# A change to a kernel

A Trainium2 kernel in raw Bass. Each change is traced through the code before it is run; then its result is given, and at the end why.

## The inputs

From the reference program:

~~~python
kernel_name = 'mk_vit_tower_cls_d1_tok_img1024_r4_9cdd1b'
~~~

The reference program's inputs, by name, type and shape:

~~~text
x: float32 [64, 3, 96, 96]
cls_tok: float32 [1, 1, 256]
L0_tok_pixel_masks: float32 [4, 1, 168, 168]
L0_tok_conv_w: float32 [256, 3, 14, 14]
L0_tok_class_emb: float32 [256]
L0_tok_la_ln_q_g: float32 [256]
L0_tok_la_ln_q_b: float32 [256]
L0_tok_la_wq: float32 [256, 256]
L0_tok_la_ln_kv_g: float32 [256]
L0_tok_la_ln_kv_b: float32 [256]
L0_tok_la_wkv: float32 [256, 512]
L0_tok_la_proj_w: float32 [256, 256]
L0_tok_la_proj_b: float32 [256]
L0_tok_ga_ln_q_g: float32 [256]
L0_tok_ga_ln_q_b: float32 [256]
L0_tok_ga_wq: float32 [256, 256]
L0_tok_ga_ln_kv_g: float32 [256]
L0_tok_ga_ln_kv_b: float32 [256]
L0_tok_ga_wkv: float32 [256, 512]
L0_tok_ga_proj_w: float32 [256, 256]
L0_tok_ga_proj_b: float32 [256]
L0_tok_mod_w: float32 [256, 256]
L0_tok_mod_b: float32 [256]
L0_attn_Wq: float32 [256, 128]
L0_attn_Wk: float32 [256, 32]
L0_attn_Wv: float32 [256, 64]
L0_attn_Wp: float32 [256, 256]
L0_attn_bp: float32 [256]
L0_ffn_gate_w: float32 [256, 8]
L0_ffn_gate_up_w: float32 [8, 256, 1024]
L0_ffn_down_w: float32 [8, 512, 256]
~~~

## The kernel

This version passes the check below. Parts that the changes do not touch are left out, as marked.

~~~python
from contextlib import ExitStack
import numpy as np
import concourse.bass as bass
import concourse.mybir as mybir
from concourse.alu_op_type import AluOpType as ALU
F32 = mybir.dt.float32
F32R = mybir.dt.float32r
ACT = mybir.ActivationFunctionType
AX = mybir.AxisListType
P = 128
B = 64
PATCH, GRID = 14, 6
KC = 3 * PATCH * PATCH
KCH = [(k * P, min(P, KC - k * P)) for k in range(-(-KC // P))]
C = 256
CC = C // P
NW = 9
TILES = 2 * NW
GT = 3
GROUPS = TILES // GT
HL, DL = 8, 32
T = 6
H, DQ, DV, KG = 16, 8, 16, 4
HS = H // 2
QW, KW, VW = H * DQ, KG * DQ, KG * DV
E, F = 8, 512
FQ = F // P
RT = 3
ROWS = RT * P
EPS = 1e-5
HI, LO = 0, 1
PRODUCTS = [(HI, HI), (HI, LO), (LO, HI)]
# ... lines 33 to 38 stand in the diff
    at, out = 0, {}
    for name, width in items:
# ... lines 41 to 43 left out
TOK_W, TOK_N = columns([
    ("wkv", CC * 2 * C), ("wq", CC * C), ("kv_g", CC), ("kv_b", CC), ("q_g", CC), ("q_b", CC),
    ("gq_g", CC), ("gq_b", CC), ("gkv_g", CC), ("gkv_b", CC), ("proj", CC * C), ("gwq", CC * C),
    ("gwkT", CC * C), ("gwv", CC * C), ("gproj", CC * C), ("mod", CC * C)])
ATT_W, ATT_N = columns([("qkv", CC * (QW + KW + VW)), ("wp", CC * C), ("gate", CC * E)])
CON_W, CON_N = columns([("ident", P), ("alibi", T * T * HS), ("headmask", CC * HL), ("expand", C),
                        ("earlier", E * E), ("later", E * E)])
# ... lines 51 to 67 stand in the diff
def tower_kernel(nc, xa, xb, conv_w, tok_w, att_w, consts, biases, rows, ffn_w, out):
    ctx = ExitStack()
    with ctx:
        def sb(name, shape, dt=F32):
            return ctx.enter_context(nc.sbuf_tensor(name, shape, dt))
        def sem(name):
            return ctx.enter_context(nc.semaphore(name))
# ... lines 75 to 78 left out
        con = sb("con", [P, CON_N])
        bias = sb("bias", [P, BIAS_N])
        base = sb("base", [P, C])
        gpb = sb("gpb", [P, C])
        crow = sb("crow", [1, C])
        pe_rows = sb("pe_rows", [P, 2, NW, C])
        stats = sb("stats", [P, GT, 6])
        mv = sb("mv", [P, len(LNS), GT, 2])
        veps = sb("veps", [P, len(LNS), GT])
        rstd = sb("rstd", [P, len(LNS), GT])
        mhalf = sb("mhalf", [P, GT])
        one = sb("one", [1, 1])
        normed = sb("normed", [P, 2, GT, C])
# ... lines 92 to 102 stand in the diff
        aggT = sb("aggT", [P, CC, P])
        lo = sb("lo", [P, 2, C])
# ... lines 105 to 108 left out
        clsT = sb("clsT", [P, CC])
# ... lines 110 to 129 left out
        def carve(space, *shapes):
            at, views = 0, []
            for shape in shapes:
                n = int(np.prod(shape))
                v, at = space[:, at:at + n], at + n
                names = "abcd"[:len(shape)]
# ... lines 136 to 142 stand in the diff
        ffn_raw = raw[:, :].rearrange("p (s n) -> p s n", s=2)
        a_raw = ffn_raw[:, :, 0:FQ * FFN_A].rearrange("p s (q n) -> p s q n", q=FQ)
        b_raw = ffn_raw[:, :, FQ * FFN_A:].rearrange("p s (q n) -> p s q n", q=FQ)
        xs, cws, lns, wkvs = carve(split[:, :], (2, 2, len(KCH) * GT * P), (2, len(KCH), C),
                                   (2, 2, CC * GT * P), (2, CC * 2 * C))
        aws, bws, hids, ms = carve(split[:, :], (FQ, 2, FFN_A), (2, 2, FQ * FFN_B), (2, 2 * FQ, ROWS), (2, CC, ROWS))
        (hT,) = carve(tok[:, 0:CC * 3 * C], (CC, T, 2, B))
        (qk,) = carve(vprod[:, :, :].rearrange("p n c -> p (n c)"), (T, T, HS * DQ))
        pv_at = [i * (i + 1) // 2 for i in range(T + 1)]
        pv, gatt = carve(window[:, :], (pv_at[T], HS * DV), (4, B))
# ... lines 153 to 161 stand in the diff
        def w_tok(name, *dims):
            a, n = TOK_W[name]
            v = tok[:, a:a + n]
            return v.rearrange("p (c n) -> p c n", c=CC) if dims else v
        wq, proj = w_tok("wq", 1), w_tok("proj", 1)
        gwq, gwkT, gwv = w_tok("gwq", 1), w_tok("gwkT", 1), w_tok("gwv", 1)
        gproj, mod = w_tok("gproj", 1), w_tok("mod", 1)
# ... lines 169 to 175 left out
        ident = const("ident")
        def brow(name):
            a, n = BIAS_W[name]
            return bias[:, a:a + n]
        filled = [sem(f"filled{i}") for i in range(8)]
        drained = [sem(f"drained{i}") for i in range(8)]
        cw_hi, cw_split, wkv_hi, wkv_split = sem("cw_hi"), sem("cw_split"), sem("wkv_hi"), sem("wkv_split")
        x_hi, x_split = sem("x_hi"), sem("x_split")
        ln_full, ln_hi, ln_split = sem("ln_full"), sem("ln_hi"), sem("ln_split")
        gate_hi, gate_split, m_hi = sem("gate_hi"), sem("gate_split"), sem("m_hi")
        a_hi, a_split, b_hi, b_split = sem("a_hi"), sem("a_split"), sem("b_hi"), sem("b_split")
        hid_hi, hid_split, hid_zero = sem("hid_hi"), sem("hid_split"), sem("hid_zero")
        x_in = [sem(f"x_in{g}") for g in range(GROUPS)]
        cw_in, tok_in, att_in, con_in = sem("cw_in"), sem("tok_in"), sem("att_in"), sem("con_in")
        bias_in, ffn_in = sem("bias_in"), [sem(f"ffn_in{i}") for i in range(2)]
# ... lines 191 to 201 stand in the diff
        base_done, hb_done = sem("base_done"), sem("hb_done")
        att_step, aexp_done, ctx_done = sem("att_step"), sem("aexp_done"), sem("ctx_done")
        route_step, rexp_done = sem("route_step"), sem("rexp_done")
        gate_ready, up_ready, silu_done, hid_done = sem("gate_ready"), sem("up_ready"), sem("silu_done"), sem("hid_done")
        down_done, acc_done, out_done = sem("down_done"), sem("acc_done"), sem("out_done")
        def wait_free(eng, b, name):
            n = FILLS[b].index(name)
            if n:
                eng.wait_ge(drained[b], n)
        def wait_full(eng, b, name):
# ... lines 212 to 217 stand in the diff
            ap = ap.unsqueeze(axis)
            shape = list(ap.shape)
            shape[axis] = n
            return ap.broadcast_to(shape)
        block = ctx.enter_context(nc.Block())
        @block.sync
# ... lines 224 to 238 stand in the diff
            with sp.Fori(1, E // 2) as pair:
                for s in range(2):
                    sp.wait_ge(a_split, FQ * (2 * pair + s - 1))
                    sp.wait_ge(b_split, FQ * (2 * pair + s - 1))
                    sp.dma_start(ffn_raw[:, s, :], ffn_w[bass.ds(2 * pair + s, 1)].rearrange("o p n -> (o p) n")).then_inc(ffn_in[s], 16)
# ... lines 244 to 248 left out
            sp.dma_start(out[:, 0, :].unsqueeze(0), spread(acc[B - 1:B, 2, :], 1, B)).then_inc(out_done, 16)
            sp.dma_start(out[:, T - 1, :], acc[B:P, 2, :]).then_inc(out_done, 16)
            sp.wait_ge(out_done, 2 * RT * 16)
        @block.tensor
        def _(pe):
# ... lines 254 to 260 stand in the diff
                        a = (k * GT + j) * P
                        mm = pe.matmul(bank[b][:, 0:C], xs[0:n, g % 2, px, a:a + P], cws[0:n, pw, k, :],
                                       start=(k == 0 and m == 0), stop=(k == len(KCH) - 1 and m == 2))
                mm.then_inc(filled[b], 1)
            def turn(b, name, pieces):
                wait_free(pe, b, name)
                for n, piece in enumerate(pieces):
                    mm = pe.transpose(bank[b][:, n * P:(n + 1) * P], piece, ident)
                mm.then_inc(filled[b], 1)
            def turn_group(g):
                wait_normed(pe, f"conv{g}")
                for c in range(CC):
                    turn(2 + c, f"turn{g}", [normed[:, g % 2, j, c * P:(c + 1) * P] for j in range(GT)])
            def two_chunk(b, name, lhs, rhs):
                wait_free(pe, b, name)
                for c in range(CC):
                    mm = pe.matmul(bank[b][:, 0:C], lhs[:, c, :], rhs[:, c, :], start=(c == 0), stop=(c == CC - 1))
                mm.then_inc(filled[b], 1)
            def window_query_turn(wt):
                wait_normed(pe, f"red{wt}")
                turn(2, f"redT{wt}", [rednorm[:, wt, c * P:(c + 1) * P] for c in range(CC)])
            def window_query(wt):
                wait_copied(pe, 2, f"redT{wt}")
                two_chunk(3, f"q{wt}", redT, wq)
# ... lines 285 to 298 stand in the diff
                wait_free(pe, 3, "clsT")
                for c in range(CC):
                    mm = pe.matmul(bank[3][:, c:c + 1], crow[0:1, c * P:(c + 1) * P], one[0:1, 0:1], start=True, stop=True)
                mm.then_inc(filled[3], 1)
            def class_query():
                pe.wait_ge(cls_step, 1)
                wait_free(pe, 3, "gq")
                for m in range(CC):
                    for c in range(CC):
                        mm = pe.matmul(bank[3][:, m:m + 1], gwq[:, c, m * P:(m + 1) * P], clsT[:, c:c + 1],
                                       start=(c == 0), stop=(c == CC - 1))
                mm.then_inc(filled[3], 1)
            def class_keys():
                pe.wait_ge(cls_step, 2)
                wait_free(pe, 3, "u")
                for m in range(CC):
                    for c in range(CC):
                        mm = pe.matmul(bank[3][:, m * HL:(m + 1) * HL], gwkT[:, c, m * P:(m + 1) * P], gqblk[:, c, :],
# ... lines 317 to 324 stand in the diff
            def tail_lo(wt):
                wait_copied(pe, 1, f"proj{wt}")
                turn(0, f"lo{wt}", [lo[:, wt, c * P:(c + 1) * P] for c in range(CC)])
            def tail_mod(wt):
                wait_copied(pe, 0, f"lo{wt}")
                two_chunk(1, f"mod{wt}", loT, mod)
# ... lines 331 to 380 stand in the diff
            tail_proj(1)
            tail_lo(1)
# ... lines 383 to 387 left out
            for c in range(CC):
                mm = pe.matmul(bank[5][0:HL, 0:2 * P], u[:, c, :], poolT[:, c, :], start=(c == 0), stop=(c == CC - 1))
            mm.then_inc(filled[5], 1)
            wait_free(pe, 4, "gvT")
            for m in range(CC):
                for c in range(CC):
                    mm = pe.matmul(bank[4][:, m * 2 * P:(m + 1) * 2 * P], gwv[:, c, m * P:(m + 1) * P], poolT[:, c, :],
# ... lines 395 to 429 left out
            turn(5, "ctxT", [ctx6[:, t, :] for t in by_tile[0:4]])
            turn(6, "ctxT", [ctx6[:, t, :] for t in by_tile[4:T]])
# ... lines 432 to 492 left out
            for b in (4, 7):
                pe.wait_ge(drained[b], len(FILLS[b]))
            with pe.Fori(0, E // 2 - 1) as pair:
                expert_pair(pair, False)
# ... lines 497 to 503 stand in the diff
            act.dma_start(base[B:P, :], rows[2:3, :].broadcast_to([B, C])).then_inc(bias_in, 16)
            act.dma_start(gpb[B:P, :], rows[1:2, :].broadcast_to([B, C])).then_inc(bias_in, 16)
            def conv_copy(i):
                wait_full(act, i % 2, f"conv{i}")
                act.copy(pe_rows[:, i // NW, i % NW, :], bank[i % 2][:, 0:C]).then_inc(drained[i % 2], 1)
            def affine(dst, src, gain, shift, c):
# ... lines 510 to 515 stand in the diff
                n = 4 * GT * P
                rest = KCH[4][1]
                act.copy(xs[:, g % 2, HI, 0:n], x_raw[:, g % 2, 0:4, :].rearrange("p k n -> p (k n)"))
                act.copy(xs[0:rest, g % 2, HI, n:], x_raw[0:rest, g % 2, 4, :]).then_inc(x_hi, 1)
            def turned(g):
                if g >= 1:
# ... lines 522 to 528 stand in the diff
                    affine(lns[:, g % 2, HI, c * GT * P:(c + 1) * GT * P], bank[2 + c][:, 0:GT * P],
                           "kv_g", "kv_b", c).then_inc(drained[2 + c], 1)
            def two_pieces(b, name, dst, gain, shift):
                wait_full(act, b, name)
                affine(dst[:, 0, :], bank[b][:, 0:P], gain, shift, 0)
                affine(dst[:, 1, :], bank[b][:, P:2 * P], gain, shift, 1).then_inc(drained[b], 1)
# ... lines 535 to 602 stand in the diff
            wait_full(act, 4, "gvT")
            act.copy(gvT[:, :, :].rearrange("p c n -> p (c n)"), bank[4][:, :]).then_inc(drained[4], 1)
# ... lines 605 to 664 left out
        def _(pool):
            pool.wait_ge(init_done, 1)
            def reciprocal_root(name, n, parts=P):
# ... lines 668 to 693 stand in the diff
                                   bws[:, s, HI, q * C:(q + 1) * C].bitcast(F32), ALU.subtract).then_inc(b_split, 1)
            with pool.Fori(0, E // 2) as pair:
# ... lines 696 to 699 left out
        def _(dve):
            def moments(name, rows, parts=P):
                k = LNS.index(name)
                for j, r in enumerate(rows):
                    ins = dve.bn_stats(stats[0:parts, j, :], r)
                ins.then_inc(stats_done, 1)
                dve.wait_ge(stats_done, k + 1)
                for j in range(len(rows)):
                    ins = dve.bn_aggr(mv[0:parts, k, j, :], stats[0:parts, j, :])
                ins.then_inc(moments_done, 1)
                dve.wait_ge(moments_done, k + 1)
                dve.tensor_scalar(veps[0:parts, k, 0:len(rows)], mv[0:parts, k, 0:len(rows), 1], EPS, None,
                                  ALU.add).then_inc(veps_done, 1)
            def normalise(name, rows, outs, parts=P):
                k = LNS.index(name)
                dve.wait_ge(rstd_done, k + 1)
                for j, (r, o) in enumerate(zip(rows, outs)):
                    ins = dve.tensor_scalar(o, r, mv[0:parts, k, j, 0:1], rstd[0:parts, k, j:j + 1], ALU.subtract, ALU.mult)
                ins.then_inc(normed_done, 1)
# ... lines 719 to 721 left out
            def group_moments(g):
                for i in (GT * g + 1, GT * g + 2):
                    wait_copied(dve, i % 2, f"conv{i}")
                moments(f"conv{g}", group_rows(g))
            def group_normalise(g):
                if g >= 2:
# ... lines 728 to 773 stand in the diff
                dve.tensor_tensor(lo[:, wt, :], bank[1][:, 0:C], redb[:, wt, :], ALU.add).then_inc(drained[1], 1)
                wait_copied(dve, 1, f"proj{wt}")
                moments(f"pool{wt}", [lo[:, wt, :]])
# ... lines 777 to 785 left out
            dve.memset(mhalf[:, :], -0.5).then_inc(init_done, 1)
            dve.memset(one[:, :], 1.0).then_inc(init_done, 1)
            dve.memset(gaggT[:, :, :], 0.0).then_inc(init_done, 1)
            dve.memset(gpb[0:B, :], 0.0).then_inc(init_done, 1)
# ... lines 790 to 796 stand in the diff
                                  xs[0:rest, g % 2, HI, n:].bitcast(F32), ALU.subtract).then_inc(x_split, 1)
            def turned_lo(g):
                dve.wait_ge(ln_full, CC * (g + 1))
                for c in range(CC):
# ... lines 801 to 882 stand in the diff
                wait_full(dve, 1, f"in{j}")
                dve.tensor_copy(hT[:, 1, t0:t1 + 1:t1 - t0, :, :],
                                spread(bank[1][:, 0:P].rearrange("p (t b) -> p t b", t=2), 2, 2)).then_inc(drained[1], 1)
            gs = bank[5][0:HL, 0:2 * P]
# ... lines 887 to 1043 left out
    xa = np.ascontiguousarray(v[:4 * P].reshape(4, P, GROUPS, GT * P).transpose(2, 1, 0, 3)).reshape(GROUPS, P, 4 * GT * P)
    xb = np.ascontiguousarray(v[4 * P:].transpose(1, 0, 2))
# ... lines 1046 to 1066 left out
    con = np.zeros((P, CON_N), np.float32)
# ... lines 1068 to 1092 left out
~~~

## The check

Each version is built for the chip and then run in the instruction-level simulator with its race detector on. The run must end, and the outputs must be finite and agree with the reference within bounds. A version can fail by a data race, a semaphore race, a deadlock, NaN or inf, wrong values, a read of memory that it has not written, or a refusal by the build. The simulator fills memory that was never written with NaN and refuses most reads of bytes that still belong to an earlier tile.

## Change 1, to the kernel above

~~~diff
--- before.py
+++ after.py
@@ -33,6 +33,7 @@
 COL_TILES = (2, 0, 1)
 FIRST = B - 2
 NCOL = 3 * P - FIRST
+POOL_FROM = 3
 AHEAD_A, AHEAD_B = 3, 2
 TOKENS = [(1, 2), (3, 4), (0, 5)]
 def columns(items):
@@ -51,17 +52,18 @@
 BIAS_W, BIAS_N = columns([("proj_b", C), ("mod_b", C), ("bp", C)])
 FFN_A, FFN_B = CC * 2 * P, C
 FFN_N = FQ * (FFN_A + FFN_B)
-LNS = ["class", "conv0", "conv1", "conv2", "red0", "conv3", "conv4", "conv5", "red1",
+LNS = ["conv0", "conv1", "class", "conv2", "conv3", "conv4", "red0", "conv5", "red1",
        "pool0", "in0", "pool1", "in1", "in2", "mid"]
+KV_BANKS = 4
 FILLS = [
     [f"conv{i}" for i in range(0, TILES, 2)] + ["agg0", "lo0", "agg1", "lo1", "in0", "in1", "in2", "wp0"],
     [f"conv{i}" for i in range(1, TILES, 2)] + ["proj0", "mod0", "proj1", "mod1", "in0", "in1", "in2", "wp1"],
-    ["turn0", "turn1", "redT0", "turn2", "turn3", "turn4", "redT1", "turn5", "poolT0", "poolT1", "qkv0", "mid"],
-    ["turn0", "turn1", "q0", "turn2", "turn3", "clsT", "turn4", "gq", "q1", "turn5", "u", "qkv1", "mid"],
-    [f"k{i}" for i in range(0, TILES, 2)] + ["gvT", "qkv2", "router"],
-    [f"k{i}" for i in range(1, TILES, 2)] + ["gscore", "ctxT"],
-    [f"v{i}" for i in range(0, TILES, 2)] + ["grep", "ctxT"],
-    [f"v{i}" for i in range(1, TILES, 2)] + ["gproj", "wp2"],
+    ["turn0", "turn1", "turn2", "turn3", "redT0", "turn4", "turn5", "redT1", "poolT0", "poolT1", "qkv0", "mid"],
+    ["turn0", "turn1", "turn2", "clsT", "turn3", "gq", "q0", "turn4", "u", "turn5", "q1", "qkv1", "mid"],
+    [f"kv{i}" for i in range(0, TILES, KV_BANKS)] + ["gvT", "qkv2", "router"],
+    [f"kv{i}" for i in range(1, TILES, KV_BANKS)] + ["gscore", "ctxT"],
+    [f"kv{i}" for i in range(2, TILES, KV_BANKS)] + ["grep", "ctxT"],
+    [f"kv{i}" for i in range(3, TILES, KV_BANKS)] + ["gproj", "wp2"],
 ]
 SPLIT_N = max(2 * 2 * len(KCH) * GT * P + 2 * len(KCH) * C + 2 * 2 * CC * GT * P + 2 * CC * 2 * C,
               FQ * 2 * FFN_A + 2 * 2 * FQ * FFN_B + 2 * 2 * FQ * ROWS + 2 * CC * ROWS)
@@ -92,11 +94,12 @@
         lnf = sb("lnf", [P, CC, GT * P])
         window = sb("window", [P, 6 * 2 * C])
         redT = sb("redT", [P, CC, P])
-        kprod = sb("kprod", [P, NW, C])
-        v_rows = sb("v_rows", [P, 2, NW, C])
+        kv_rows = sb("kv_rows", [P, 3, NW, C])
+        keys = kv_rows[:, 0, :, :]
         sc = sb("sc", [P, 2, NW, HL])
         scs = sb("scs", [P, 2, NW, HL])
         pr = sb("pr", [P, 2, NW, HL])
+        pn = sb("pn", [P, 2, NW, HL])
         smx = sb("smx", [P, 2, HL])
         ssum = sb("ssum", [P, 2, HL])
         srec = sb("srec", [P, 2, HL])
@@ -136,7 +139,7 @@
                 views.append(v if len(shape) == 1 else v.rearrange(f"p ({' '.join(names)}) -> p {' '.join(names)}", **dict(zip(names, shape))))
             assert at <= space.shape[1]
             return views
-        red, redb, rednorm, q_rows, aggu, agg = carve(window[:, :], *[(2, C)] * 6)
+        red, redb, rednorm, q_rows, redsum = carve(window[:, :], *[(2, C)] * 5)
         vprod = sb("vprod", [P, NW, C])
         gsplit = sb("gsplit", [P, 2, CC, E], F32R)
         x_raw, cw_raw = carve(raw[:, :], (2, len(KCH), GT * P), (len(KCH), C))
@@ -153,9 +156,9 @@
         inn, hb, acc, midn, ctxT, h = carve(pe_rows[:, :, :, :].rearrange("p w n c -> p (w n c)"),
                                             (RT, C), (RT, C), (RT, C), (RT, C), (2, T, B), (RT, C))
         q6, k6, v6, s6, s6b, s6c, p6, ctxu, ctx6, gsub = carve(
-            v_rows[:, :, :, :].rearrange("p w n c -> p (w n c)"), (T, HS * DQ), (T, 2, KW), (T, 2, VW),
+            kv_rows[:, 1:3, :, :].rearrange("p w n c -> p (w n c)"), (T, HS * DQ), (T, 2, KW), (T, 2, VW),
             (T * T * HS,), (T, T, HS), (T, T, HS), (T, T, HS), (T, HS * DV), (T, HS * DV), (4, B))
-        gvT, gprod, ge, gt, ge2, gt2, both, gexp = carve(kprod[:, :, :].rearrange("p n c -> p (n c)"),
+        gvT, gprod, ge, gt, ge2, gt2, both, gexp = carve(keys.rearrange("p n c -> p (n c)"),
                                                    (CC, 2 * P), (CC, 2 * P), *[(RT, E, E)] * 5, (4, B))
         sg, hidf = carve(normed[:, :, :, :].rearrange("p s j c -> p (s j c)"), (2, NCOL), (2, NCOL))
         bank = [ctx.enter_context(nc.psum_tensor(f"bank{i}", [P, 512], F32)) for i in range(8)]
@@ -191,11 +194,15 @@
         init_done = sem("init_done")
         stats_done, moments_done, veps_done = sem("stats_done"), sem("moments_done"), sem("veps_done")
         rstd_done, normed_done = sem("rstd_done"), sem("normed_done")
-        red_sum, red_done, redb_done = sem("red_sum"), sem("red_done"), sem("redb_done")
-        agg_sum, max_done = sem("agg_sum"), sem("max_done")
+        red_done, redb_done = sem("red_done"), sem("redb_done")
+        max_done = sem("max_done")
+        x0_hi, x0_split = sem("x0_hi"), sem("x0_split")
+        x_lo_step = sem("x_lo_step")
+        x_split_pool = sem("x_split_pool")
+        sum_step = sem("sum_step")
+        vprod_done = sem("vprod_done")
         soft_step = sem("soft_step")
         exp_done = sem("exp_done")
-        agg_done = sem("agg_done")
         cls_step = sem("cls_step")
         cls_scaled = sem("cls_scaled")
         gexp_done, gstep = sem("gexp_done"), sem("gstep")
@@ -212,6 +219,13 @@
             eng.wait_ge(filled[b], FILLS[b].index(name) + 1)
         def wait_copied(eng, b, name):
             eng.wait_ge(drained[b], FILLS[b].index(name) + 1)
+        def wait_split(eng, g):
+            if g == 0:
+                eng.wait_ge(x0_split, GT)
+            elif g < POOL_FROM:
+                eng.wait_ge(x_split, g)
+            else:
+                eng.wait_ge(x_split_pool, g - POOL_FROM + 1)
         def wait_normed(eng, name):
             eng.wait_ge(normed_done, LNS.index(name) + 1)
         def spread(ap, axis, n):
@@ -224,15 +238,19 @@
         def _(sp):
             sp.dma_start(cw_raw[:, 0:4, :], conv_w[0:4 * P, :].rearrange("(k p) c -> p k c", p=P)).then_inc(cw_in, 16)
             sp.dma_start(cw_raw[0:KCH[4][1], 4, :], conv_w[4 * P:KC, :]).then_inc(cw_in, 16)
-            for g in range(GROUPS):
+            for g in range(1, GROUPS):
                 if g >= 2:
-                    sp.wait_ge(x_split, g - 1)
+                    wait_split(sp, g - 2)
                 sp.dma_start(x_raw[:, g % 2, 0:4, :], xa[g].rearrange("p (k n) -> p k n", k=4)).then_inc(x_in[g], 16)
                 sp.dma_start(x_raw[0:KCH[4][1], g % 2, 4, :], xb[g]).then_inc(x_in[g], 16)
                 if g == 1:
+                    sp.dma_start(con[:, :], consts).then_inc(con_in, 16)
+                if g == 2:
                     sp.dma_start(tok[:, :], tok_w).then_inc(tok_in, 16)
+                if g == 3:
                     sp.dma_start(att[:, :], att_w).then_inc(att_in, 16)
-            sp.wait_ge(x_split, GROUPS)
+            for g in (GROUPS - 2, GROUPS - 1):
+                wait_split(sp, g)
             sp.wait_ge(cw_split, 1)
             for e in range(2):
                 sp.dma_start(ffn_raw[:, e, :], ffn_w[e]).then_inc(ffn_in[e], 16)
@@ -254,7 +272,10 @@
             def conv(i):
                 b = i % 2
                 g, j = divmod(i, GT)
-                pe.wait_ge(x_split, g + 1)
+                if g == 0:
+                    pe.wait_ge(x0_split, j + 1)
+                else:
+                    wait_split(pe, g)
                 wait_free(pe, b, f"conv{i}")
                 for k, (_, n) in enumerate(KCH):
                     for m, (px, pw) in enumerate(PRODUCTS):
@@ -285,14 +306,14 @@
             def keys_values(i):
                 g, j = divmod(i, GT)
                 pe.wait_ge(ln_split, g + 1)
-                for half, b in ((0, 4 + i % 2), (1, 6 + i % 2)):
-                    wait_free(pe, b, f"{'kv'[half]}{i}")
-                    for c in range(CC):
-                        for m, (px, pw) in enumerate(PRODUCTS):
-                            a, aw = (c * GT + j) * P, (2 * c + half) * C
-                            mm = pe.matmul(bank[b][:, 0:C], lns[:, g % 2, px, a:a + P], wkvs[:, pw, aw:aw + C],
-                                           start=(c == 0 and m == 0), stop=(c == CC - 1 and m == 2))
-                    mm.then_inc(filled[b], 1)
+                b = 4 + i % KV_BANKS
+                wait_free(pe, b, f"kv{i}")
+                for c in range(CC):
+                    for m, (px, pw) in enumerate(PRODUCTS):
+                        a, aw = (c * GT + j) * P, 2 * c * C
+                        mm = pe.matmul(bank[b][:, :], lns[:, g % 2, px, a:a + P], wkvs[:, pw, aw:aw + 2 * C],
+                                       start=(c == 0 and m == 0), stop=(c == CC - 1 and m == 2))
+                mm.then_inc(filled[b], 1)
             def class_column():
                 wait_normed(pe, "class")
                 pe.wait_ge(init_done, 3)
@@ -317,8 +338,14 @@
                                        start=(c == 0), stop=(c == CC - 1))
                 mm.then_inc(filled[3], 1)
             def tail_agg(wt):
-                pe.wait_ge(agg_done, wt + 1)
-                turn(0, f"agg{wt}", [agg[:, wt, c * P:(c + 1) * P] for c in range(CC)])
+                wait_free(pe, 0, f"agg{wt}")
+                for c in range(CC):
+                    for n in range(NW):
+                        if c == 0 and n % 3 == 0:
+                            pe.wait_ge(vprod_done, 3 * wt + n // 3 + 1)
+                        mm = pe.matmul(bank[0][:, c * P:(c + 1) * P], vprod[:, n, c * P:(c + 1) * P], ident,
+                                       start=(n == 0), stop=(n == NW - 1))
+                mm.then_inc(filled[0], 1)
             def tail_proj(wt):
                 wait_copied(pe, 0, f"agg{wt}")
                 two_chunk(1, f"proj{wt}", aggT, proj)
@@ -331,50 +358,44 @@
             def tail_pool(wt):
                 wait_normed(pe, f"pool{wt}")
                 turn(2, f"poolT{wt}", [poolnorm[:, wt, c * P:(c + 1) * P] for c in range(CC)])
+            def conv_group(g):
+                for i in range(GT * g, GT * (g + 1)):
+                    conv(i)
+            def keys_values_group(g):
+                for i in range(GT * g, GT * (g + 1)):
+                    keys_values(i)
             pe.wait_ge(cw_split, 1)
-            for i in range(0, 6):
-                conv(i)
+            conv_group(0)
+            conv_group(1)
             pe.wait_ge(con_in, 32)
             turn_group(0)
-            for i in range(6, 9):
-                conv(i)
+            conv_group(2)
             turn_group(1)
-            for i in range(9, 12):
-                conv(i)
+            pe.wait_ge(wkv_split, 1)
+            keys_values_group(0)
+            conv_group(3)
+            turn_group(2)
+            class_column()
+            keys_values_group(1)
+            conv_group(4)
+            turn_group(3)
+            keys_values_group(2)
+            pe.wait_ge(tok_in, 16)
+            class_query()
             window_query_turn(0)
-            conv(12)
-            pe.wait_ge(tok_in, 16)
+            conv_group(5)
             window_query(0)
-            pe.wait_ge(wkv_split, 1)
-            for i in range(0, 3):
-                keys_values(i)
-            turn_group(2)
-            conv(13)
-            keys_values(3)
-            conv(14)
-            keys_values(4)
-            turn_group(3)
-            keys_values(5)
-            class_column()
-            for i in range(15, 18):
-                conv(i)
-                keys_values(i - 9)
             turn_group(4)
-            class_query()
+            keys_values_group(3)
+            class_keys()
+            turn_group(5)
             window_query_turn(1)
+            keys_values_group(4)
             window_query(1)
-            for i in range(9, 12):
-                keys_values(i)
-            turn_group(5)
-            class_keys()
-            for i in range(12, 15):
-                keys_values(i)
+            keys_values_group(5)
             tail_agg(0)
-            keys_values(15)
             tail_proj(0)
-            keys_values(16)
             tail_lo(0)
-            keys_values(17)
             tail_mod(0)
             tail_pool(0)
             tail_agg(1)
@@ -497,7 +518,8 @@
             expert_pair(E // 2 - 1, True)
         @block.scalar
         def _(act):
-            act.dma_start(con[:, :], consts).then_inc(con_in, 16)
+            act.dma_start(x_raw[:, 0, 0:4, :], xa[0].rearrange("p (k n) -> p k n", k=4)).then_inc(x_in[0], 16)
+            act.dma_start(x_raw[0:KCH[4][1], 0, 4, :], xb[0]).then_inc(x_in[0], 16)
             act.dma_start(crow[:, :], rows[2:3, :]).then_inc(con_in, 16)
             act.dma_start(bias[:, :], biases.broadcast_to([P, BIAS_N])).then_inc(bias_in, 16)
             act.dma_start(base[0:B, :], rows[0:1, :].broadcast_to([B, C])).then_inc(bias_in, 16)
@@ -510,6 +532,13 @@
                 return act.activation(dst, src, ACT.Identity, scale=w_tok(gain)[:, c:c + 1], bias=w_tok(shift)[:, c:c + 1])
             def patches_hi(g):
                 act.wait_ge(x_in[g], 32)
+                if g == 0:
+                    for j in range(GT):
+                        cols = slice(j * P, (j + 1) * P)
+                        dst = xs[:, 0, HI, :].rearrange("p (k n) -> p k n", k=len(KCH))
+                        act.copy(dst[:, 0:4, cols], x_raw[:, 0, 0:4, cols])
+                        act.copy(dst[0:KCH[4][1], 4, cols], x_raw[0:KCH[4][1], 0, 4, cols]).then_inc(x0_hi, 1)
+                    return
                 if g >= 2:
                     i = GT * (g - 1) - 1
                     wait_full(act, i % 2, f"conv{i}")
@@ -522,7 +551,7 @@
                     act.wait_ge(ln_split, g)
                 if g >= 2:
                     i = GT * (g - 1) - 1
-                    wait_full(act, 6 + i % 2, f"v{i}")
+                    wait_full(act, 4 + i % KV_BANKS, f"kv{i}")
                 for c in range(CC):
                     wait_full(act, 2 + c, f"turn{g}")
                     affine(lnf[:, c, :], bank[2 + c][:, 0:GT * P], "kv_g", "kv_b", c).then_inc(ln_full, 1)
@@ -535,68 +564,58 @@
             def query_copy(wt):
                 wait_full(act, 3, f"q{wt}")
                 act.copy(q_rows[:, wt, :], bank[3][:, 0:C]).then_inc(drained[3], 1)
-            def values_copy(i):
-                wait_full(act, 6 + i % 2, f"v{i}")
-                act.copy(v_rows[:, i // NW, i % NW, :], bank[6 + i % 2][:, 0:C]).then_inc(drained[6 + i % 2], 1)
+            def keys_values_copy(g):
+                for i in range(GT * g, GT * (g + 1)):
+                    wt, n = divmod(i, NW)
+                    b = 4 + i % KV_BANKS
+                    wait_full(act, b, f"kv{i}")
+                    if i == NW:
+                        act.wait_ge(soft_step, 2)
+                    act.copy(kv_rows[:, 0:wt + 2:wt + 1, n, :], bank[b][:, :].rearrange("p (k c) -> p k c", k=2)).then_inc(drained[b], 1)
+            def conv_copies(g):
+                for i in range(GT * g, GT * (g + 1)):
+                    conv_copy(i)
             def copy_pair(name, dst):
                 wait_full(act, 0, name)
                 act.copy(dst[:, :, :].rearrange("p c n -> p (c n)"), bank[0][:, 0:2 * P]).then_inc(drained[0], 1)
             def window_exp(wt):
-                act.wait_ge(soft_step, 6 * wt + 3)
+                act.wait_ge(soft_step, 7 * wt + 4)
                 act.activation(pr[:, wt, :, :], scs[:, wt, :, :], ACT.Exp, scale=C ** -0.5).then_inc(exp_done, 1)
-            act.wait_ge(cw_in, 32)
-            act.copy(cws[:, HI, 0:4, :], cw_raw[:, 0:4, :])
-            act.copy(cws[0:KCH[4][1], HI, 4, :], cw_raw[0:KCH[4][1], 4, :]).then_inc(cw_hi, 1)
             patches_hi(0)
             patches_hi(1)
-            for i in range(0, 3):
-                conv_copy(i)
+            conv_copies(0)
             patches_hi(2)
-            for i in range(3, 6):
-                conv_copy(i)
+            conv_copies(1)
             act.wait_ge(tok_in, 16)
             turned(0)
+            act.copy(wkvs[:, HI, :], w_tok("wkv")).then_inc(wkv_hi, 1)
             patches_hi(3)
-            act.copy(wkvs[:, HI, :], w_tok("wkv")).then_inc(wkv_hi, 1)
-            for i in range(6, 9):
-                conv_copy(i)
+            conv_copies(2)
             turned(1)
             patches_hi(4)
-            for i in range(9, 12):
-                conv_copy(i)
+            keys_values_copy(0)
+            conv_copies(3)
+            turned(2)
+            patches_hi(5)
+            keys_values_copy(1)
+            conv_copies(4)
+            turned(3)
+            keys_values_copy(2)
             two_pieces(2, "redT0", redT, "q_g", "q_b")
-            conv_copy(12)
+            conv_copies(5)
             query_copy(0)
-            values_copy(0)
-            values_copy(1)
-            turned(2)
-            values_copy(2)
-            patches_hi(5)
-            conv_copy(13)
-            values_copy(3)
-            conv_copy(14)
-            values_copy(4)
-            turned(3)
-            values_copy(5)
-            for i in range(15, 18):
-                conv_copy(i)
-                values_copy(i - 9)
             turned(4)
+            window_exp(0)
+            keys_values_copy(3)
+            turned(5)
             two_pieces(2, "redT1", redT, "q_g", "q_b")
+            keys_values_copy(4)
             query_copy(1)
-            values_copy(9)
-            window_exp(0)
-            values_copy(10)
-            turned(5)
-            for i in range(11, 15):
-                values_copy(i)
+            keys_values_copy(5)
             copy_pair("agg0", aggT)
-            values_copy(15)
-            values_copy(16)
+            window_exp(1)
             copy_pair("lo0", loT)
-            values_copy(17)
             two_pieces(2, "poolT0", poolT[:, :, 0:P], "gkv_g", "gkv_b")
-            window_exp(1)
             copy_pair("agg1", aggT)
             copy_pair("lo1", loT)
             two_pieces(2, "poolT1", poolT[:, :, P:2 * P], "gkv_g", "gkv_b")
@@ -668,26 +687,79 @@
                 k = LNS.index(name)
                 pool.wait_ge(veps_done, k + 1)
                 pool.tensor_tensor(rstd[0:parts, k, 0:n], veps[0:parts, k, 0:n], mhalf[0:parts, 0:n], ALU.pow).then_inc(rstd_done, 1)
+            def window_sum(g):
+                wt, first = divmod(GT * g, NW)
+                for j in range(GT):
+                    i, n = GT * g + j, first + j
+                    if n == 0:
+                        continue
+                    for k in ((i - 1, i) if n == 1 else (i,)):
+                        wait_copied(pool, k % 2, f"conv{k}")
+                    step = wt * NW + n
+                    if n > 1:
+                        pool.wait_ge(sum_step, step - 1)
+                    pool.tensor_tensor(redsum[:, wt, :], pe_rows[:, wt, 0, :] if n == 1 else redsum[:, wt, :],
+                                       pe_rows[:, wt, n, :], ALU.add).then_inc(sum_step, 1)
+                if first + GT == NW:
+                    pool.wait_ge(sum_step, wt * NW + NW - 1)
+                    pool.tensor_scalar(red[:, wt, :], redsum[:, wt, :], 1.0 / NW, 0.0, ALU.mult, ALU.add).then_inc(sum_step, 1)
             def with_proj_bias(wt):
-                pool.wait_ge(red_done, wt + 1)
+                pool.wait_ge(sum_step, NW * (wt + 1))
                 pool.tensor_tensor(redb[:, wt, :], red[:, wt, :], brow("proj_b"), ALU.add).then_inc(redb_done, 1)
-            for name in LNS:
-                if name == "class":
-                    reciprocal_root(name, 1, 1)
-                    pool.wait_ge(bias_in, 64)
-                    pool.wait_ge(init_done, 4)
-                    pool.tensor_tensor(base[:, :], base[:, :], gpb[:, :], ALU.add).then_inc(base_done, 1)
-                    continue
-                reciprocal_root(name, GT if name[:-1] == "conv" or name == "mid" else 1)
-                if name in ("red0", "red1"):
-                    with_proj_bias(int(name[-1]))
-                if name in ("in0", "in1"):
-                    wait_copied(pool, 1, "mod" + name[-1])
-                if name == "in2":
-                    wait_copied(pool, 7, "gproj")
-                if name[:2] == "in":
-                    j = int(name[-1])
-                    pool.tensor_tensor(hb[:, j, :], h[:, j, :], brow("bp"), ALU.add).then_inc(hb_done, 1)
+            def patches_lo(g):
+                n = 4 * GT * P
+                rest = KCH[4][1]
+                pool.wait_ge(x_hi, g)
+                pool.tensor_tensor(xs[:, g % 2, LO, 0:n], x_raw[:, g % 2, 0:4, :].rearrange("p k n -> p (k n)"),
+                                   xs[:, g % 2, HI, 0:n].bitcast(F32), ALU.subtract).then_inc(x_lo_step, 1)
+                pool.wait_ge(x_lo_step, g - POOL_FROM + 1)
+                pool.tensor_tensor(xs[0:rest, g % 2, LO, n:], x_raw[0:rest, g % 2, 4, :],
+                                   xs[0:rest, g % 2, HI, n:].bitcast(F32), ALU.subtract).then_inc(x_split_pool, 1)
+            def weighted_values(wt):
+                pool.wait_ge(soft_step, 7 * wt + 7)
+                for k in range(3):
+                    ns = slice(3 * k, 3 * k + 3)
+                    for i in range(NW * wt + 3 * k, NW * wt + 3 * k + 3):
+                        wait_copied(pool, 4 + i % KV_BANKS, f"kv{i}")
+                    pool.tensor_tensor(vprod[:, ns, :].rearrange("p n (h d) -> p (n h) d", h=HL),
+                                       kv_rows[:, 1 + wt, ns, :].rearrange("p n (h d) -> p (n h) d", h=HL),
+                                       spread(pn[:, wt, ns, :].rearrange("p n h -> p (n h)"), 2, DL), ALU.mult).then_inc(vprod_done, 1)
+            def out_bias(j, b, name):
+                wait_copied(pool, b, name)
+                pool.tensor_tensor(hb[:, j, :], h[:, j, :], brow("bp"), ALU.add).then_inc(hb_done, 1)
+            window_sum(0)
+            reciprocal_root("conv0", GT)
+            window_sum(1)
+            reciprocal_root("conv1", GT)
+            pool.wait_ge(bias_in, 64)
+            pool.wait_ge(init_done, 4)
+            pool.tensor_tensor(base[:, :], base[:, :], gpb[:, :], ALU.add).then_inc(base_done, 1)
+            reciprocal_root("class", 1, 1)
+            patches_lo(3)
+            window_sum(2)
+            reciprocal_root("conv2", GT)
+            patches_lo(4)
+            window_sum(3)
+            reciprocal_root("conv3", GT)
+            patches_lo(5)
+            window_sum(4)
+            reciprocal_root("conv4", GT)
+            reciprocal_root("red0", 1)
+            with_proj_bias(0)
+            window_sum(5)
+            reciprocal_root("conv5", GT)
+            reciprocal_root("red1", 1)
+            with_proj_bias(1)
+            weighted_values(0)
+            reciprocal_root("pool0", 1)
+            reciprocal_root("in0", 1)
+            out_bias(0, 1, "mod0")
+            reciprocal_root("pool1", 1)
+            reciprocal_root("in1", 1)
+            out_bias(1, 1, "mod1")
+            reciprocal_root("in2", 1)
+            out_bias(2, 7, "gproj")
+            reciprocal_root("mid", GT)
             def down_lo(s, q, n):
                 pool.wait_ge(b_hi, n + 1)
                 pool.tensor_tensor(bws[:, s, LO, q * C:(q + 1) * C], b_raw[:, s, q, :],
@@ -728,46 +800,36 @@
                     wait_full(dve, 3, f"turn{g - 2}")
                 normalise(f"conv{g}", group_rows(g), [normed[:, g % 2, j, :] for j in range(GT)])
             def window_mean(wt):
-                dve.tensor_reduce(kprod[:, 0, :], pe_rows[:, wt, :, :].rearrange("p n c -> p c n"), AX.X,
-                                  ALU.add).then_inc(red_sum, 1)
-                dve.wait_ge(red_sum, wt + 1)
-                dve.tensor_scalar(red[:, wt, :], kprod[:, 0, :], 1.0 / NW, None, ALU.mult).then_inc(red_done, 1)
-                dve.wait_ge(red_done, wt + 1)
+                dve.wait_ge(sum_step, NW * (wt + 1))
                 moments(f"red{wt}", [red[:, wt, :]])
                 normalise(f"red{wt}", [red[:, wt, :]], [rednorm[:, wt, :]])
-            def key_product(i):
-                wt, n = divmod(i, NW)
-                if n == 0:
-                    wait_copied(dve, 3, f"q{wt}")
-                wait_full(dve, 4 + i % 2, f"k{i}")
-                dve.tensor_tensor(kprod[:, n, :], bank[4 + i % 2][:, 0:C], q_rows[:, wt, :], ALU.mult).then_inc(drained[4 + i % 2], 1)
             def window_scores(wt):
-                for b in (4, 5):
-                    i = NW * wt + NW - 1 - (NW * wt + NW - 1 + b) % 2
-                    wait_copied(dve, b, f"k{i}")
-                dve.tensor_reduce(sc[:, wt, :, :], kprod[:, :, :].rearrange("p n (h d) -> p n h d", h=HL), AX.X,
+                for i in range(NW * wt + NW - KV_BANKS, NW * wt + NW):
+                    wait_copied(dve, 4 + i % KV_BANKS, f"kv{i}")
+                wait_copied(dve, 3, f"q{wt}")
+                dve.tensor_tensor(keys, keys, spread(q_rows[:, wt, :], 1, NW), ALU.mult).then_inc(soft_step, 1)
+                dve.wait_ge(soft_step, 7 * wt + 1)
+                dve.tensor_reduce(sc[:, wt, :, :], keys.rearrange("p n (h d) -> p n h d", h=HL), AX.X,
                                   ALU.add).then_inc(soft_step, 1)
-                dve.wait_ge(soft_step, 6 * wt + 1)
+                dve.wait_ge(soft_step, 7 * wt + 2)
                 dve.tensor_reduce(smx[:, wt, :], sc[:, wt, :, :].rearrange("p n h -> p h n"), AX.X, ALU.max).then_inc(soft_step, 1)
-                dve.wait_ge(soft_step, 6 * wt + 2)
+                dve.wait_ge(soft_step, 7 * wt + 3)
                 dve.tensor_tensor(scs[:, wt, :, :], sc[:, wt, :, :], spread(smx[:, wt, :], 1, NW), ALU.subtract).then_inc(soft_step, 1)
-            def window_values(wt):
+            def window_weights(wt):
                 dve.wait_ge(exp_done, wt + 1)
                 dve.tensor_reduce(ssum[:, wt, :], pr[:, wt, :, :].rearrange("p n h -> p h n"), AX.X, ALU.add).then_inc(soft_step, 1)
-                for i in (NW * wt + NW - 2, NW * wt + NW - 1):
-                    wait_copied(dve, 6 + i % 2, f"v{i}")
-                dve.tensor_tensor(vprod[:, :, :].rearrange("p n (h d) -> p (n h) d", h=HL),
-                                  v_rows[:, wt, :, :].rearrange("p n (h d) -> p (n h) d", h=HL),
-                                  spread(pr[:, wt, :, :].rearrange("p n h -> p (n h)"), 2, DL), ALU.mult).then_inc(soft_step, 1)
-                dve.wait_ge(soft_step, 6 * wt + 4)
+                dve.wait_ge(soft_step, 7 * wt + 5)
                 dve.reciprocal(srec[:, wt, :], ssum[:, wt, :]).then_inc(soft_step, 1)
-                dve.wait_ge(soft_step, 6 * wt + 5)
-                dve.tensor_reduce(aggu[:, wt, :], vprod[:, :, :].rearrange("p n c -> p c n"), AX.X, ALU.add).then_inc(agg_sum, 1)
-                dve.wait_ge(agg_sum, wt + 1)
-                dve.wait_ge(soft_step, 6 * wt + 6)
-                dve.tensor_tensor(agg[:, wt, :].rearrange("p (h d) -> p h d", h=HL),
-                                  aggu[:, wt, :].rearrange("p (h d) -> p h d", h=HL),
-                                  spread(srec[:, wt, :], 2, DL), ALU.mult).then_inc(agg_done, 1)
+                dve.wait_ge(soft_step, 7 * wt + 6)
+                dve.tensor_tensor(pn[:, wt, :, :], pr[:, wt, :, :], spread(srec[:, wt, :], 1, NW), ALU.mult).then_inc(soft_step, 1)
+            def weighted_values(wt):
+                dve.wait_ge(soft_step, 7 * wt + 7)
+                wait_full(dve, 0, "agg0")
+                for k in range(3):
+                    ns = slice(3 * k, 3 * k + 3)
+                    dve.tensor_tensor(vprod[:, ns, :].rearrange("p n (h d) -> p (n h) d", h=HL),
+                                      kv_rows[:, 1 + wt, ns, :].rearrange("p n (h d) -> p (n h) d", h=HL),
+                                      spread(pn[:, wt, ns, :].rearrange("p n h -> p (n h)"), 2, DL), ALU.mult).then_inc(vprod_done, 1)
             def local_out(wt):
                 wait_full(dve, 1, f"proj{wt}")
                 dve.wait_ge(redb_done, wt + 1)
@@ -790,7 +852,17 @@
             def patches_lo(g):
                 n = 4 * GT * P
                 rest = KCH[4][1]
-                dve.wait_ge(x_hi, g + 1)
+                if g == 0:
+                    part = [xs[:, 0, k, :].rearrange("p (k n) -> p k n", k=len(KCH)) for k in (HI, LO)]
+                    for j in range(GT):
+                        cols = slice(j * P, (j + 1) * P)
+                        dve.wait_ge(x0_hi, j + 1)
+                        dve.tensor_tensor(part[LO][:, 0:4, cols], x_raw[:, 0, 0:4, cols], part[HI][:, 0:4, cols].bitcast(F32),
+                                          ALU.subtract)
+                        dve.tensor_tensor(part[LO][0:rest, 4, cols], x_raw[0:rest, 0, 4, cols],
+                                          part[HI][0:rest, 4, cols].bitcast(F32), ALU.subtract).then_inc(x0_split, 1)
+                    return
+                dve.wait_ge(x_hi, g)
                 dve.tensor_tensor(xs[:, g % 2, LO, 0:n], x_raw[:, g % 2, 0:4, :].rearrange("p k n -> p (k n)"),
                                   xs[:, g % 2, HI, 0:n].bitcast(F32), ALU.subtract)
                 dve.tensor_tensor(xs[0:rest, g % 2, LO, n:], x_raw[0:rest, g % 2, 4, :],
@@ -801,82 +873,68 @@
                     wait_copied(dve, 2 + c, f"turn{g}")
                 dve.tensor_tensor(lns[:, g % 2, LO, :], lnf[:, :, :].rearrange("p c n -> p (c n)"),
                                   lns[:, g % 2, HI, :].bitcast(F32), ALU.subtract).then_inc(ln_split, 1)
+            dve.wait_ge(cw_in, 32)
+            rest = KCH[4][1]
+            dve.tensor_copy(cws[:, HI, 0:4, :], cw_raw[:, 0:4, :])
+            dve.tensor_copy(cws[0:rest, HI, 4, :], cw_raw[0:rest, 4, :]).then_inc(cw_hi, 1)
             dve.wait_ge(cw_hi, 1)
             dve.tensor_tensor(cws[:, LO, 0:4, :], cw_raw[:, 0:4, :], cws[:, HI, 0:4, :].bitcast(F32), ALU.subtract)
-            rest = KCH[4][1]
             dve.tensor_tensor(cws[0:rest, LO, 4, :], cw_raw[0:rest, 4, :], cws[0:rest, HI, 4, :].bitcast(F32),
                               ALU.subtract).then_inc(cw_split, 1)
             patches_lo(0)
             patches_lo(1)
-            dve.wait_ge(con_in, 32)
-            moments("class", [crow[0:1, :]], 1)
-            normalise("class", [crow[0:1, :]], [crow[0:1, :]], 1)
             group_moments(0)
             group_normalise(0)
             patches_lo(2)
             group_moments(1)
             group_normalise(1)
+            dve.wait_ge(con_in, 32)
+            moments("class", [crow[0:1, :]], 1)
             turned_lo(0)
-            patches_lo(3)
             dve.wait_ge(wkv_hi, 1)
             dve.tensor_tensor(wkvs[:, LO, :], w_tok("wkv"), wkvs[:, HI, :].bitcast(F32), ALU.subtract).then_inc(wkv_split, 1)
+            normalise("class", [crow[0:1, :]], [crow[0:1, :]], 1)
             group_moments(2)
             group_normalise(2)
             turned_lo(1)
-            patches_lo(4)
-            window_mean(0)
-            for i in range(0, 3):
-                key_product(i)
+            group_moments(3)
+            group_normalise(3)
             turned_lo(2)
-            patches_lo(5)
-            group_moments(3)
-            key_product(3)
-            group_normalise(3)
-            key_product(4)
-            key_product(5)
             wait_full(dve, 3, "clsT")
             dve.tensor_tensor(clsm[:, :], bank[3][:, 0:CC], w_tok("gq_g"), ALU.mult).then_inc(drained[3], 1)
             wait_copied(dve, 3, "clsT")
             dve.tensor_tensor(clsT[:, :], clsm[:, :], w_tok("gq_b"), ALU.add).then_inc(cls_step, 1)
+            group_moments(4)
+            group_normalise(4)
             turned_lo(3)
-            group_moments(4)
-            key_product(6)
-            group_normalise(4)
-            key_product(7)
-            key_product(8)
-            turned_lo(4)
-            group_moments(5)
-            group_normalise(5)
+            window_mean(0)
             wait_full(dve, 3, "gq")
             dve.tensor_scalar(gqc[:, :], bank[3][:, 0:CC], C ** -0.5, None, ALU.mult).then_inc(drained[3], 1)
             wait_copied(dve, 3, "gq")
             dve.tensor_tensor(gqblk[:, :, :], const("headmask").rearrange("p (c h) -> p c h", c=CC),
                               spread(gqc[:, :], 2, HL), ALU.mult).then_inc(cls_step, 1)
+            group_moments(5)
+            group_normalise(5)
             window_scores(0)
+            turned_lo(4)
             window_mean(1)
-            for i in range(9, 12):
-                key_product(i)
-            turned_lo(5)
-            window_values(0)
-            key_product(12)
             wait_full(dve, 3, "u")
             dve.tensor_copy(u[:, :, :].rearrange("p c h -> p (c h)"), bank[3][:, 0:CC * HL]).then_inc(drained[3], 1)
-            for i in range(13, 16):
-                key_product(i)
+            window_weights(0)
+            turned_lo(5)
+            window_scores(1)
             dve.wait_ge(bias_in, 64)
             local_out(0)
-            key_product(16)
+            window_weights(1)
+            weighted_values(1)
             pool_normalise(0)
-            key_product(17)
-            window_scores(1)
             patch_out(0)
             in_normalise(0)
-            window_values(1)
             local_out(1)
             pool_normalise(1)
             patch_out(1)
             in_normalise(1)
-            wait_full(dve, 7, f"v{TILES - 1}")
+            wait_full(dve, 4 + (TILES - 1) % KV_BANKS, f"kv{TILES - 1}")
             dve.memset(hids[:, :, :, 0:FIRST].bitcast(F32), 0.0).then_inc(hid_zero, 1)
             def hT_copy(j):
                 t0, t1 = TOKENS[j]
~~~

### Trace

1. Hunks in order.
   - `POOL_FROM = 3`; `LNS` reordered; `FILLS` regrouped for banks 2 to 7, with `KV_BANKS = 4`.
   - `kprod` and `v_rows` merge into `kv_rows` of [P,3,NW,C]; `pn` added; `redsum` replaces `aggu, agg` in `window`; late aliases repointed.
   - Semaphores `x0_hi`, `x0_split`, `x_lo_step`, `x_split_pool`, `sum_step` and `vprod_done` added; `red_sum`, `agg_sum` and `agg_done` removed; `wait_split` added.
   - SP: group 0 loads move to ACT; `con`, `tok` and `att` loads move to g = 1, 2, 3.
   - PE: `conv` waits; 512-wide `kv`; `tail_agg` becomes an accumulation against `ident`; new order.
   - ACT: split `patches_hi(0)`, `keys_values_copy`, new order.
   - Pool: `window_sum`, `patches_lo`, `weighted_values`, new order.
   - DVE: `cws` copy, new softmax steps, second-window `weighted_values`, new order.

2. Do the fill lists match PE's order? Bank 2 is issued as turn0, 1, 2, 3, redT0, turn4, turn5, redT1, poolT0, as listed. Bank 3 is issued as turn0, 1, 2, clsT, turn3, gq, q0, turn4, u, turn5, q1, as listed. The kv fills are kv0,4,8,12,16 / 1,5,9,13,17 / 2,6,10,14 / 3,7,11,15, and `b = 4 + i % KV_BANKS` agrees. ACT's drains on bank 3 (turn, q) and DVE's (clsT, gq, u) each wait for their own fill.

3. Does LayerNorm order agree on DVE and Pool? DVE moments run conv0, conv1, class, conv2, conv3, conv4, red0, conv5, red1, then pool0, in0, pool1, in1. Pool's `reciprocal_root` calls follow exactly that list. Class normalise is third, before group 2, so `normed_done` also counts correctly.

4. Group 0 input. ACT issues two loads worth 32 on `x_in[0]`, then `act.wait_ge(x_in[g], 32)`. For j = 0, 1, 2, ACT copies columns 0:128, 128:256, 256:384 and `x0_hi` reaches 1, 2, 3. DVE waits `j + 1`, and PE waits `x0_split >= j + 1`. Row 4 uses 588 − 512 = 76 partitions, and PE reads `0:n` with n = 76. No unwritten bytes are read.

5. Later groups. `x_hi` counts from g = 1, so DVE waits 1 and 2 for groups 1 and 2. Pool waits 3, 4, 5 and counts `x_split_pool` 1, 2, 3, with `x_lo_step` 1, 2, 3 between its halves. SP's load at g = 2 waits `x0_split >= 3`; at 3, `x_split >= 1`; at 4, `x_split >= 2`; at 5, `x_split_pool >= 1`. The FFN load waits 2 and 3. Could Pool overwrite `xs` under PE? For g = 3, ACT first passed `wait_full` of conv5 before incrementing `x_hi`; g = 4 and 5 use conv8 and conv11. Each slot is free.

6. Constants. `con` (16) and `crow` (16) still total 32 on `con_in`. PE's `tok` read waits `tok_in`; DVE's reads come after `wkv_hi`, which ACT raises after `tok_in`.

7. `window_sum`. Window 0: n = 1 starts with no wait and raises the count to 1; n = 8 waits 7 and raises 8; the mean waits 8 and raises 9. Window 1: n = 1 gives 10, n = 2 waits 10, n = 8 waits 16 and raises 17, the mean raises 18. `window_mean` waits 9 and 18. Pool touches only SBUF, legal under the Trainium skill's PSUM page. n = 1 waits both conv copies. `redsum` occupies columns 2048 to 2560 of 3072, and DVE's wait for 18 covers its last use before `pv` can reuse the space.

8. The kv product. `aw = 2 * c * C` takes K then V of chunk c, 512 fp32 columns, exactly one bank. The copy's slice `0:wt + 2:wt + 1` gives rows 0,1 for wt = 0 and 0,2 for wt = 1. Does kv9 overwrite keys still being scored? `act.wait_ge(soft_step, 2)` follows both the in-place product and its reduction, so it does not. `window_scores` waits kv5..8 and kv14..17, one per bank, and the q copy.

9. Soft steps, offset 7·wt: product 1, reduce 2, max 3, subtract 4, sum 5, reciprocal 6, `pn` 7. `window_exp` waits 4 and 11. DVE's successive reads wait 1, 2, 3, 5, 6. Pool waits 7 and DVE's second window waits 14. All agree.

10. Can DVE's window 1 writes of `vprod` race Pool or PE? DVE waits `agg0` full, whose matmuls needed `vprod_done` 1, 2, 3, all from Pool. DVE then supplies 4, 5, 6, which PE waits on for wt = 1. A shared semaphore with two producers could be ambiguous, but `wait_full(dve, 0, "agg0")` orders the second producer after the first.

11. `tail_agg` value: vprod.T @ ident summed over nine n equals the transposed aggregate in the layout of the former turn. The c = 1 start clears bits over the bank, but the c = 0 group has finished and its data stays, as the PSUM page states. `wait_free` waits for conv16's drain. `pn` is already normalised, so no scaling is lost.

12. Deadlock, early part. PE turn_group(0) needs normed conv0, which needs conv0..2 copied by ACT after `patches_hi(1)`; that holds. ACT `turned(0)` follows, then `patches_hi(3)` (conv5 is done). PE kv group 0 needs `wkv_split`, and DVE reaches it after `turned_lo(0)`. conv_group(3) needs Pool `patches_lo(3)`, after class; class moments need only `con`. clsT needs turn2 drained by ACT `turned(2)`, placed after conv_copies(3). ACT's kv copy 1 waits for PE after class_column, already fed.

13. Middle. turn3 needs clsT drained; DVE does this after `turned_lo(2)`, which needs `turned(2)`. gq needs turn3 drained. redT0 needs red0, whose Pool root follows conv4's; conv4 needs only conv_copies(4). DVE's gq wait comes after red0, and class_query precedes the red turn on PE. q0 is copied before `turned(4)`. `window_exp(0)` waits step 4 from `window_scores(0)`, before `turned_lo(4)` on DVE, so no cycle. turn5 needs u drained, after `window_mean(1)`, which needs only conv5 roots and sums.

14. Late part. `window_scores(1)` needs kv17 copied and q1; ACT reaches both before agg0. agg0 needs Pool's products after step 7, which DVE gave before scores 1. `window_exp(1)` needs 11, given before `local_out(0)`. lo0 is copied after it, mod0 follows, then poolT0 and agg1. No cycle.

15. Reuse. `lns` slots: `turned(2)` waits kv2, `turned(5)` waits kv11, both last readers. `lnf` is held by `ln_split >= g`. `hids` memset waits kv17. `gvT` overlays keys; ACT passed soft step 11 after DVE's last reads. `normed` waits turn g−2 on bank 3, the later bank. `q6` and the rest lie on rows 1:3, read last before agg1, on which token work depends. Later waits of the attention section are left out; the printed `len(FILLS[b])` follows the shorter lists.

16. Space: the merge keeps 27 rows of C; `pn` adds 576 bytes per partition, small growth. The `cws` copy on DVE writes F32R and the low part subtracts that same stored value after `cw_hi`, so the split stays consistent. Whether left-out lines still name removed buffers cannot be seen.

17. Weighing: every count, bank order and reuse traced closes. The riskiest new access is DVE writing `vprod` for window 1 over Pool's window 0 products, closed by `wait_full(dve, 0, "agg0")`. The forecast is a pass, with residual doubt on unseen later sections.

Verdict before the run: it passes the check (chance of passing: 84 in 100).

### Result

The version passed the check.

## Why change 1 passed

A near version deadlocked:

~~~text
DeadlockException: Deadlock detected!
simulate(): machine quiescent with 28 timeline(s) still parked — deadlock:
  core 0 I-1452: parked on SemWait { wait: SyncWait { sync_type: semaphore, id: 102, ant_name: Some("filled2"), wait_mode: sem_ge_imm, wait_value: Some(9), wait_reg: None }, receive_overhead_ns: 8 }
  core 0 I-1731: parked on SemWait { wait: SyncWait { sync_type: semaphore, id: 151, ant_name: Some("veps_done"), wait_mode: sem_ge_imm, wait_value: Some(11), wait_reg: None }, receive_overhead_ns: 35 }
[cut]
~~~

From that version to this one:

~~~diff
--- before.py
+++ after.py
@@ -614,7 +614,7 @@
             keys_values_copy(5)
             copy_pair("agg0", aggT)
+            window_exp(1)
             copy_pair("lo0", loT)
             two_pieces(2, "poolT0", poolT[:, :, 0:P], "gkv_g", "gkv_b")
-            window_exp(1)
             copy_pair("agg1", aggT)
             copy_pair("lo1", loT)
~~~

The fragile place is the end of the first window, where ACT and DVE each wait on the other.

DVE runs `window_weights(1)`, which opens with `dve.wait_ge(exp_done, wt + 1)`, so it needs 2. Only afterwards does it reach `pool_normalise(0)`. PE's `tail_pool(0)` waits for that normalise before filling bank 2 with `poolT0`. ACT's `two_pieces(2, "poolT0", ...)` waits for this fill.

In this version `window_exp(1)` stands before `copy_pair("lo0", loT)`. It needs `soft_step` 11, which `window_scores(1)` supplies ahead of `local_out(0)`, so `exp_done` reaches 2 and DVE goes on.

The near version put `window_exp(1)` after `poolT0`. ACT then waited for poolT0, PE for pool0's normalise, DVE for the exponential, and the exponential stood behind ACT's own wait. The message fits: `filled2` at 9 is poolT0, ninth in `FILLS[2]`. `veps_done` at 11 is in0, eleventh in `LNS`, so Pool had finished pool0's root and was waiting for DVE. The printed part does not show the DVE wait, which is likely `exp_done` 2. The rule is the code's own: these waits on in-order streams form a cycle.

On a chip. No chip run of this version is shown, and a pass in the simulator leaves that open.

The trace in hindsight. The forecast was right. Step 14 decided it: it placed `window_exp(1)` ahead of lo0 and fed it with soft step 11. It did not state that `window_weights(1)` stands before `pool_normalise(0)`, the link that makes the position necessary.

Step 12, "class moments need only `con`", is false: they read `crow` and wait for `con_in` 32, which counts both loads. Step 13, "needs only conv5 roots and sums", is false: `window_mean(1)` also waits for red1's root, `rstd_done` 9.

The pass settles, for the simulator, the doubts of steps 15 and 16 about left-out later waits and removed names. Both rested on left-out lines.

To carry over. When in-order engine streams are reordered, follow each moved instruction's semaphore to the consumer, and check that nothing ahead of that instruction on its own engine waits for work the consumer does later.
